# A change to a kernel

A Trainium2 kernel in Tile for eight cores. Each change is traced through the code before it is run; then its result is given, and at the end why.

## The inputs

From the reference program:

~~~python
kernel_name = 'mk_seq_preln_d1_jaxref_r4_49629d'
~~~

The reference program's inputs, by name, type and shape, before any split over the cores:

~~~text
L0_attn_x: bfloat16 [16, 512, 256]
L0_attn_wq: bfloat16 [256, 256]
L0_attn_bq: bfloat16 [256]
L0_attn_wk: bfloat16 [256, 256]
L0_attn_bk: bfloat16 [256]
L0_attn_wv: bfloat16 [256, 256]
L0_attn_bv: bfloat16 [256]
L0_attn_wbeta: bfloat16 [256, 16]
L0_attn_bbeta: bfloat16 [16]
L0_attn_wo: bfloat16 [256, 256]
L0_attn_bo: bfloat16 [256]
L0_attn_w1: bfloat16 [256, 1024]
L0_attn_b1: bfloat16 [1024]
L0_attn_w2: bfloat16 [1024, 256]
L0_attn_b2: bfloat16 [256]
L0_attn_ln1_scale: bfloat16 [256]
L0_attn_ln2_scale: bfloat16 [256]
L0_ffn_weight: bfloat16 [256, 256]
L0_ffn_disha: bfloat16 [64, 256]
~~~

## The kernel

This version passes the check below.

~~~python
import numpy as np
import ml_dtypes
import concourse.bass as bass
import concourse.tile as tile
from concourse import mybir
from concourse.kernels.custom_comms import mesh
BF = mybir.dt.bfloat16
F32 = mybir.dt.float32
I32 = mybir.dt.int32
AF = mybir.ActivationFunctionType
OP = mybir.AluOpType
AX = mybir.AxisListType
P = 128
MAGIC = float(0x5F3759DF)
LAG = 12.0
def input_shard_spec():
    return {"L0_attn_x": (("core_a", "core_b", "hbm"), None, None)}
def _consts():
    p = np.arange(P)
    c = np.zeros((P, 672), np.float32)
    c[:, 0:128] = np.eye(P)
    c[0, 128:256] = 1.0
    t = np.arange(32)
    c[:, 256:288] = (p[:, None] % 32 <= t[None, :]).astype(np.float32)
    c[:, 288:416] = (p[:, None] // 16 == p[None, :] // 16).astype(np.float32)
    tt = np.arange(16)
    c[:, 416:672] = -(tt[None, :] <= tt[:, None]).astype(np.float32).reshape(1, 256)
    f = np.zeros((P, 2), np.float32)
    f[:, 0] = (p % 32 < 16).astype(np.float32)
    f[:, 1] = (p % 32 >= 16).astype(np.float32)
    return c.astype(ml_dtypes.bfloat16), f
def kernel(tc, ins, outs):
    nc = tc.nc
    out = outs[0]
    x = ins["L0_attn_x"]
    g = {k[3:]: v for k, v in ins.items()}
    cb, cf = _consts()
    cb_d = nc.inline_tensor(cb)
    cf_d = nc.inline_tensor(cf)
    U4, H = 4, 16
    UO = (0, 2, 1, 3)
    NS = U4 * H
    from contextlib import ExitStack
    with ExitStack() as es:
        W = es.enter_context(tc.tile_pool(name="w", bufs=1))
        S = es.enter_context(tc.tile_pool(name="s", bufs=2))
        S1 = es.enter_context(tc.tile_pool(name="s1", bufs=1))
        S4 = es.enter_context(tc.tile_pool(name="s4", bufs=4))
        PB = es.enter_context(tc.tile_pool(name="pb", bufs=7, space=bass.MemoryType.PSUM))
        PZ = es.enter_context(tc.tile_pool(name="pz", bufs=1, space=bass.MemoryType.PSUM))
        def bank(dt=F32):
            n = 512 if dt == F32 else 1024
            return PB.tile([P, n], dt, name="bank", tag="bank")
        warm = W.tile([P, 1], F32, name="warm")
        nc.vector.memset(warm[:], 0.0)
        nc.scalar.activation(out=warm[:], in_=warm[:], func=AF.Gelu_apprx_tanh)
        xs = []
        for s in range(2):
            xt = W.tile([P, U4, 256], BF, name=f"x{s}")
            for b in range(2):
                (nc.sync if b == 0 else nc.scalar).dma_start(out=xt[:, 2 * b:2 * b + 2, :], in_=x[b, 256 * s:256 * s + 256].rearrange("(i p) d -> p i d", p=P))
            xs.append(xt)
            if s == 0:
                cst = W.tile([P, 672], BF, name="cst")
                nc.sync.dma_start(out=cst[:], in_=cb_d[:])
                wraw = W.tile([P, 2, 784], BF, name="wraw")
                lnb = W.tile([P, 14], BF, name="lnb")
                nc.scalar.dma_start(out=lnb[:, 0:2], in_=g["attn_ln1_scale"].rearrange("(k p) -> p k", p=P))
                for nm, o, n in (("attn_wq", 0, 256), ("attn_wk", 256, 256), ("attn_wv", 512, 256), ("attn_wbeta", 768, 16)):
                    nc.sync.dma_start(out=wraw[:, :, o:o + n], in_=g[nm].rearrange("(k p) n -> p k n", p=P))
        ident = cst[:, 0:128]
        onesrow = cst[:, 128:256]
        cmask = cst[:, 256:288]
        dmask = cst[:, 288:416]
        tmask = cst[:, 416:672]
        brow = W.tile([P, 528], BF, name="brow")
        brow2 = W.tile([P, 512], BF, name="brow2")
        nc.vector.memset(brow[:].bitcast(F32), 0.0)
        nc.gpsimd.memset(brow2[:], 0.0)
        for nm, o, n in (("attn_bk", 0, 256), ("attn_bv", 256, 256), ("attn_bbeta", 512, 16)):
            nc.scalar.dma_start(out=brow[0:1, o:o + n], in_=g[nm].rearrange("(o n) -> o n", o=1))
        nc.scalar.dma_start(out=lnb[:, 12:14], in_=g["attn_bq"].rearrange("(k p) -> p k", p=P))
        csf = W.tile([P, 2], F32, name="csf")
        nc.scalar.dma_start(out=csf[:], in_=cf_d[:])
        nc.scalar.dma_start(out=lnb[:, 2:4], in_=g["attn_ln2_scale"].rearrange("(k p) -> p k", p=P))
        nc.scalar.dma_start(out=lnb[:, 4:12], in_=g["attn_b1"].rearrange("(m p) -> p m", p=P))
        for nm, o in (("attn_bo", 0), ("attn_b2", 256)):
            nc.scalar.dma_start(out=brow2[0:1, o:o + 256], in_=g[nm].rearrange("(o n) -> o n", o=1))
        wo = W.tile([P, 2, 256], BF, name="wo")
        nc.sync.dma_start(out=wo[:], in_=g["attn_wo"].rearrange("(k p) n -> p k n", p=P))
        w1 = W.tile([P, 2, 1024], BF, name="w1")
        nc.sync.dma_start(out=w1[:], in_=g["attn_w1"].rearrange("(k p) n -> p k n", p=P))
        w2 = W.tile([P, 8, 256], BF, name="w2")
        nc.sync.dma_start(out=w2[:], in_=g["attn_w2"].rearrange("(k p) n -> p k n", p=P))
        wf = W.tile([P, 2, 256], BF, name="wf")
        nc.sync.dma_start(out=wf[:], in_=g["ffn_weight"].rearrange("(k p) n -> p k n", p=P))
        dsh = W.tile([P, 256], BF, name="dsh")
        nc.sync.dma_start(out=dsh[0:64, :], in_=g["ffn_disha"][:, :])
        nc.sync.dma_start(out=dsh[64:128, :], in_=g["ffn_disha"][:, :])
        lnf = W.tile([P, 14], F32, name="lnf")
        nc.vector.tensor_copy(out=lnf[:, 0:2], in_=lnb[:, 0:2])
        wqkv = W.tile([P, 2, 784], BF, name="wqkv")
        perm = lambda t_, o: t_[:, o:o + 16]
        for k in range(2):
            nc.vector.tensor_scalar(out=wqkv[:, k, 0:768], in0=wraw[:, k, 0:768], scalar1=lnf[:, k:k + 1], scalar2=None, op0=OP.mult)
            nc.vector.tensor_scalar(out=wqkv[:, k, 768:784].rearrange("p (j g q) -> p g j q", j=4, g=2), in0=wraw[:, k, 768:784].rearrange("p (g j q) -> p g j q", g=2, j=4), scalar1=lnf[:, k:k + 1], scalar2=None, op0=OP.mult)
        bbs = W.tile([P, 16], BF, name="bbs")
        nc.vector.tensor_copy(out=bbs[:].rearrange("p (j g q) -> p g j q", j=4, g=2), in_=brow[:, 512:528].rearrange("p (g j q) -> p g j q", g=2, j=4))
        nc.vector.tensor_copy(out=lnf[:, 2:14], in_=lnb[:, 2:14])
        Tbd = W.tile([P, NS, 128], BF, name="Tbd")
        Gbd = W.tile([P, NS, 128], BF, name="Gbd")
        Pbs = [W.tile([P, NS, 128], BF, name=f"Pb{s}") for s in range(2)]
        for t_ in (Gbd, Tbd, Pbs[0], Pbs[1]):
            nc.gpsimd.memset(t_[:].rearrange("p n t -> p (n t)").bitcast(F32), 0.0)
        def rsqrt(xin, n, tag, iters=2):
            y = S.tile([P, n], F32, name="rs_y" + tag)
            t = S.tile([P, n], F32, name="rs_t" + tag)
            nc.vector.tensor_scalar(out=y[:].bitcast(I32), in0=xin.bitcast(I32), scalar1=-0.5, scalar2=MAGIC, op0=OP.mult, op1=OP.add)
            for _ in range(iters):
                nc.vector.tensor_tensor(out=t[:], in0=xin, in1=y[:], op=OP.mult)
                nc.vector.scalar_tensor_tensor(out=t[:], in0=t[:], scalar=-0.5, in1=y[:], op0=OP.mult, op1=OP.mult)
                nc.vector.scalar_tensor_tensor(out=y[:], in0=t[:], scalar=1.5, in1=y[:], op0=OP.add, op1=OP.mult)
            return y
        state = {}
        pz = PZ.tile([P, 64], F32, name="pz")
        def front(s):
            mv = S.tile([P, U4, 2], F32, name="mv")
            for u in range(U4):
                st = S4.tile([P, 6], F32, name="st")
                nc.vector.bn_stats(out=st[:], in_=xs[s][:, u, :])
                nc.vector.bn_aggr(out=mv[:, u, :], in_=st[:])
            ve = S.tile([P, 2, U4], F32, name="ve")
            nc.vector.tensor_scalar(out=ve[:, 0, :], in0=mv[:, :, 1], scalar1=1e-5, scalar2=None, op0=OP.add)
            nc.vector.tensor_scalar(out=ve[:, 1, :], in0=mv[:, :, 1], scalar1=1.0 + 1e-6, scalar2=1e-11, op0=OP.mult, op1=OP.add)
            rs2 = rsqrt(ve[:].rearrange("p a u -> p (a u)"), 2 * U4, "a")
            rstd, rc = rs2[:, 0:U4], rs2[:, U4:2 * U4]
            x1 = W.tile([P, U4, 256], BF, name=f"x1_{s}")
            h = S1.tile([P, U4, 256], BF, name="h")
            for u in range(U4):
                nc.vector.tensor_scalar(out=h[:, u, :], in0=xs[s][:, u, :], scalar1=mv[:, u, 0:1], scalar2=rc[:, u:u + 1], op0=OP.subtract, op1=OP.mult)
                nc.gpsimd.tensor_scalar(out=x1[:, u, :], in0=xs[s][:, u, :], scalar1=mv[:, u, 0:1], scalar2=rstd[:, u:u + 1], op0=OP.subtract, op1=OP.mult)
            yield 1.5
            hT = S1.tile([P, 2, 512], BF, name="hT")
            for k in range(2):
                pt = bank(BF)
                for u in range(U4):
                    nc.tensor.transpose(pt[:, u * 128:(u + 1) * 128], h[:, u, k * 128:(k + 1) * 128], ident)
                nc.scalar.copy(out=hT[:, k, :], in_=pt[:, 0:512])
            yield 2
            KV = W.tile([P, U4, 2, 256], BF, name=f"KV{s}")
            ss = S.tile([P, U4, H], F32, name="ss")
            for u in range(U4):
                p1 = bank()
                for k in range(2):
                    nc.tensor.matmul(p1[:], lhsT=hT[:, k, u * 128:(u + 1) * 128], rhs=wqkv[:, k, 256:768], start=(k == 0), stop=False)
                nc.tensor.matmul(p1[:], lhsT=onesrow, rhs=brow[:, 0:512], start=False, stop=True)
                nc.scalar.copy(out=KV[:, u, :, :].rearrange("p a e -> p (a e)"), in_=p1[:])
                ksq = S.tile([P, 256], BF, name="ksq")
                nc.scalar.activation(out=ksq[:], in_=p1[:, 0:256], func=AF.Square)
                nc.vector.tensor_reduce(out=ss[:, u, :], in_=ksq[:].rearrange("p (h e) -> p h e", e=16), axis=AX.X, op=OP.add)
            yield 4
            pbt = bank()
            for u in range(U4):
                sl = slice(u * 16, u * 16 + 16)
                for k in range(2):
                    nc.tensor.matmul(pbt[:, sl], lhsT=hT[:, k, u * 128:(u + 1) * 128], rhs=wqkv[:, k, 768:784], start=(k == 0), stop=False)
                nc.tensor.matmul(pbt[:, sl], lhsT=onesrow, rhs=bbs[:], start=False, stop=True)
            bt = S.tile([P, NS], F32, name="bt")
            nc.scalar.activation(out=bt[:], in_=pbt[:, 0:64], func=AF.Tanh, scale=0.5)
            beta = S.tile([P, NS], BF, name="beta")
            nc.vector.tensor_scalar(out=beta[:], in0=bt[:], scalar1=0.5, scalar2=0.5, op0=OP.mult, op1=OP.add)
            ssf = ss[:].rearrange("p u h -> p (u h)")
            yk = rsqrt(ssf, NS, "k")
            nk = S.tile([P, U4, H], F32, name="nk")
            nkf = nk[:].rearrange("p u h -> p (u h)")
            nc.vector.tensor_tensor(out=nkf, in0=ssf, in1=yk[:], op=OP.mult)
            nc.vector.tensor_scalar(out=nkf, in0=nkf, scalar1=1e-6, scalar2=None, op0=OP.add)
            nc.vector.reciprocal(out=nkf, in_=nkf)
            for u in range(U4):
                kv_ = KV[:, u, 0, :].rearrange("p (h e) -> p h e", e=16)
                nc.vector.tensor_tensor(out=kv_, in0=kv_, in1=nk[:, u, :].unsqueeze(2).broadcast_to([P, H, 16]), op=OP.mult)
            yield 5
            KQT = W.tile([P, 2, 2, 512], BF, name=f"KQT{s}")
            KTm = S1.tile([P, 2, 2, 512], BF, name="KTm")
            for gi in range(2):
                pq = bank()
                for k in range(2):
                    nc.tensor.matmul(pq[:], lhsT=wqkv[:, k, gi * 128:(gi + 1) * 128], rhs=hT[:, k, :], start=(k == 0), stop=(k == 1))
                nc.scalar.activation(out=KQT[:, gi, 1, :], in_=pq[:], func=AF.Identity, bias=lnf[:, 12 + gi:13 + gi])
            pt = bank(BF)
            for gi in range(2):
                for u in range(U4):
                    nc.tensor.transpose(pt[:, gi * 512 + u * 128:gi * 512 + (u + 1) * 128], KV[:, u, 0, gi * 128:(gi + 1) * 128], ident)
            nc.scalar.copy(out=KQT[:, :, 0, :], in_=pt[:].rearrange("p (g n) -> p g n", g=2))
            for q in range(2):
                nc.vector.tensor_scalar(out=KTm[:, q, :, :], in0=KQT[:, :, 0, :], scalar1=csf[:, q:q + 1], scalar2=None, op0=OP.mult)
            yield 3
            Gc = S1.tile([P, NS, 32], BF, name="Gc")
            Pc = S1.tile([P, NS, 32], BF, name="Pc")
            for up in range(2):
                gb = [bank() for _ in range(4)]
                yield 0
                for u2 in range(2):
                    u = up * 2 + u2
                    for gq in range(4):
                        gi, q = gq // 2, gq % 2
                        for r in range(4):
                            tk = slice(u * 128 + 32 * r, u * 128 + 32 * r + 32)
                            for j in range(4):
                                sl = slice(32 * j, 32 * j + 32)
                                nc.tensor.matmul(gb[j][32 * r:32 * r + 32, (u2 * 4 + gq) * 64:(u2 * 4 + gq + 1) * 64].rearrange("p (a t) -> p a t", a=2),
                                                 lhsT=KTm[sl, q, gi, tk], rhs=KQT[sl, gi, :, tk], start=True, stop=True)
                for j in range(4):
                    src = gb[j][:].rearrange("p (u m a t) -> p u m a t", u=2, m=4, a=2)
                    dv = lambda t_: t_.rearrange("p (u j m) t -> p u j m t", u=4, j=4)[:, 2 * up:2 * up + 2, j, :, :]
                    nc.scalar.copy(out=dv(Gc[:]), in_=src[:, :, :, 0, :])
                    nc.vector.tensor_tensor(out=dv(Pc[:]), in0=src[:, :, :, 1, :], in1=cmask.unsqueeze(1).unsqueeze(1).broadcast_to([P, 2, 4, 32]), op=OP.mult)
            for r in range(4):
                nc.sync.dma_start(out=Pbs[s][32 * r:32 * r + 32, :, 32 * r:32 * r + 32], in_=Pc[32 * r:32 * r + 32, :, :])
            yield 6
            bl_p = bank(BF)
            for hf in range(2):
                sl = slice(64 * hf, 64 * hf + 64)
                nc.tensor.transpose(bl_p[sl, 0:64], beta[sl, :], cst[sl, 64 * hf:64 * hf + 64])
            nbl = S.tile([P, 4, 16], BF, name="nbl")
            nc.vector.tensor_scalar(out=nbl[:].rearrange("p u t -> p (u t)"), in0=bl_p[:, 0:64], scalar1=-1.0, scalar2=None, op0=OP.mult)
            BM = S1.tile([P, 16, 4, 16], BF, name="BM")
            for u in range(4):
                nc.gpsimd.tensor_tensor(out=BM[:, :, u, :], in0=tmask.rearrange("p (t j) -> p t j", t=16), in1=nbl[:, u, :].unsqueeze(1).broadcast_to([P, 16, 16]), op=OP.mult)
            AL = S1.tile([P, 16, 16, 4], BF, name="AL")
            for par in range(2):
                gl = bank(BF)
                for t in range(16):
                    for hf in range(2):
                        sl = slice(64 * hf, 64 * hf + 64)
                        nc.tensor.transpose(gl[sl, t * 64:(t + 1) * 64], Gc[sl, :, par * 16 + t], cst[sl, 64 * hf:64 * hf + 64])
                glv = gl[:].rearrange("p (t c q s) -> p c t q s", t=16, c=2, q=2)
                for c2 in range(2):
                    nc.vector.tensor_tensor(out=AL[:, :, :, c2 * 2 + par], in0=glv[:, c2, :, par, :], in1=nbl[:, c2 * 2 + par, :].unsqueeze(2).broadcast_to([P, 16, 16]), op=OP.mult)
            nc.gpsimd.memset(AL[:].rearrange("p t s u -> p (t s) u")[:, 0:256:17, :], 1.0)
            yield 5
            for t in range(1, 15):
                n = 15 - t
                tmp = S.tile([P, 56 * 4], BF, name="tmp")
                tv = tmp[:, 0:n * t * 4].rearrange("p (s j u) -> p s j u", s=n, j=t)
                nc.vector.tensor_tensor(out=tv, in0=AL[:, t + 1:16, t, :].unsqueeze(2).broadcast_to([P, n, t, 4]), in1=AL[:, t, 0:t, :].unsqueeze(1).broadcast_to([P, n, t, 4]), op=OP.mult)
                nc.vector.tensor_tensor(out=AL[:, t + 1:16, 0:t, :], in0=AL[:, t + 1:16, 0:t, :], in1=tv, op=OP.add)
            yield 9
            TL = S1.tile([P, 16, 4, 16], BF, name="TL")
            nc.vector.tensor_tensor(out=TL[:], in0=AL[:].rearrange("p t s u -> p t u s"), in1=BM[:], op=OP.mult)
            tp = bank(BF)
            for t in range(16):
                for hf in range(2):
                    sl = slice(64 * hf, 64 * hf + 64)
                    nc.tensor.transpose(tp[sl, t * 64:(t + 1) * 64], TL[sl, t, :, :].rearrange("p u s -> p (u s)"), cst[sl, 64 * hf:64 * hf + 64])
            Tc = S1.tile([P, NS, 2, 16], BF, name="Tc")
            for q in range(2):
                nc.scalar.activation(out=Tc[:, :, q, :], in_=tp[:].rearrange("p (t n) -> p n t", t=16), func=AF.Copy, scale=csf[:, q:q + 1])
            if s == 1:
                yield "X0"
            for r in range(4):
                nc.sync.dma_start(out=Gbd[32 * r:32 * r + 16, :, 32 * r + 16:32 * r + 32], in_=Gc[32 * r:32 * r + 16, :, 16:32])
            for r, eng in ((2, nc.scalar.copy), (0, nc.vector.tensor_copy), (3, nc.gpsimd.tensor_copy), (1, nc.vector.tensor_copy)):
                eng(out=Tbd[32 * r:32 * r + 32, :, 32 * r:32 * r + 32], in_=Tc[32 * r:32 * r + 32, :, :, :].rearrange("p n q t -> p n (q t)"))
            yield 3
            Xf = S.tile([P, U4, 2, 256], BF, name="Xf")
            hslot = lambda hh: (hh % 8) // 2 * 4 + hh // 8 * 2 + hh % 2
            cv = lambda t_, hh: t_.rearrange("p (a e) -> p a e", a=2)[:, :, hh * 16:(hh + 1) * 16]
            fl = lambda t_: t_.rearrange("p a e -> p (a e)")
            XB = S1.tile([P, 2, U4, 2, 256], BF, name="XB", tag="gt")
            X0, B1 = XB[:, 0], XB[:, 1]
            def apply(M, src, evac):
                for u in UO:
                    pa = bank()
                    for hh in range(H):
                        nc.tensor.matmul(cv(pa[:], hh), lhsT=M[:, u * 16 + hslot(hh), :], rhs=src[:, u, :, hh * 16:(hh + 1) * 16], start=True, stop=True)
                    evac(u, pa)
            apply(Tbd, KV, lambda u, pa: nc.scalar.mul(out=fl(X0[:, u]), in_=pa[:], mul=-1.0))
            yield 2
            apply(Gbd, X0, lambda u, pa: nc.vector.tensor_tensor(out=fl(B1[:, u]), in0=pa[:], in1=fl(KV[:, u]), op=OP.add))
            yield 2
            apply(Tbd, B1, lambda u, pa: nc.scalar.copy(out=fl(Xf[:, u]), in_=pa[:]))
            done.add(f"X{s}")
            yield 3
            WTn = S.tile([P, 2, 512], BF, name="WTn")
            pt = bank(BF)
            for gi in range(2):
                for u in range(U4):
                    nc.tensor.transpose(pt[:, gi * 512 + u * 128:gi * 512 + (u + 1) * 128], Xf[:, u, 0, gi * 128:(gi + 1) * 128], ident)
            nc.scalar.mul(out=WTn[:].rearrange("p g n -> p (g n)"), in_=pt[:], mul=-1.0)
            yield 2
            Fb = S1.tile([P, 8, 4, 128], BF, name="Fb")
            Dc = S1.tile([P, 8, 4, 16], BF, name="Dc")
            for i2 in range(2):
                yield 3 if i2 else 0
                fb = [bank() for _ in range(4)]
                for bg in range(4):
                    b, gi = bg // 2, bg % 2
                    gs = slice(gi * 128, gi * 128 + 128)
                    for r in range(4):
                        qs = slice(32 * r, 32 * r + 32)
                        u = b * 2 + i2
                        nc.tensor.matmul(fb[r][:, bg * 128:(bg + 1) * 128], lhsT=Xf[qs, u, 0, gs], rhs=KV[qs, u, 0, gs], start=True, stop=True)
                for r in range(4):
                    nc.vector.scalar_tensor_tensor(out=Fb[:, i2 * 4 + r, :, :], in0=fb[r][:].rearrange("p (m n) -> p m n", m=4), scalar=-1.0, in1=dmask.unsqueeze(1).broadcast_to([P, 4, 128]), op0=OP.mult, op1=OP.mult)
                db = [bank() for _ in range(4)]
                for bg in range(4):
                    b, gi = bg // 2, bg % 2
                    u = b * 2 + i2
                    for j in range(4):
                        hs = slice(gi * 128 + 32 * j, gi * 128 + 32 * j + 32)
                        for r in range(4):
                            qs = slice(32 * r, 32 * r + 32)
                            nc.tensor.matmul(db[r][32 * j:32 * j + 32, bg * 32:(bg + 1) * 32], lhsT=KV[qs, u, 0, hs], rhs=Xf[qs, u, 1, hs], start=True, stop=True)
                for r in range(4):
                    dt_ = S.tile([P, 4, 16], F32, name="dt")
                    dv = db[r][:, 0:128].rearrange("p (m a e) -> p m a e", m=4, a=2)
                    nc.scalar.activation(out=dt_[:], in_=dv[:, :, 0, :], func=AF.Copy, scale=csf[:, 0:1])
                    nc.vector.scalar_tensor_tensor(out=Dc[:, i2 * 4 + r, :, :], in0=dv[:, :, 1, :], scalar=csf[:, 1:2], in1=dt_[:], op0=OP.mult, op1=OP.add)
            state[s] = dict(x1=x1, KV=KV, KQT=KQT, Xf=Xf, WTn=WTn, Fb=Fb, Dc=Dc)
        Zall = W.tile([P, 17, 64], BF, name="Zall")
        nc.gpsimd.memset(Zall[:, 0, :], 0.0)
        def widen(s, cc):
            Zw = state[s]["Zw"]
            eng = nc.vector if cc % 2 == 0 else nc.gpsimd
            eng.tensor_tensor(out=Zw[:, cc, :, :, :], in0=Zall[:, 8 * s + cc, :].rearrange("p (m e) -> p m e", e=16).unsqueeze(2).broadcast_to([P, 4, 8, 16]),
                              in1=dmask.rearrange("p (h e) -> p h e", e=16).unsqueeze(1).broadcast_to([P, 4, 8, 16]), op=OP.mult)
        def scan(s):
            Fb, Dc = state[s]["Fb"], state[s]["Dc"]
            state[s]["Zw"] = S1.tile([P, 8, 4, 8, 16], BF, name="Zw")
            for cc in range(8):
                c = 8 * s + cc
                if c < 15:
                    nc.tensor.matmul(pz[:], lhsT=ident, rhs=Dc[:, cc, :, :].rearrange("p m e -> p (m e)"), start=(c == 0), stop=True, skip_group_check=True)
                    if c:
                        for bg in range(4):
                            nc.tensor.matmul(pz[:, bg * 16:(bg + 1) * 16], lhsT=Fb[:, cc, bg, :], rhs=Zall[:, c, bg * 16:(bg + 1) * 16], start=False, stop=True, skip_group_check=True)
                    nc.vector.tensor_copy(out=Zall[:, c + 1, :], in_=pz[:])
                if c:
                    widen(s, cc)
                yield 0.7
        def attn_out(s):
            st = state[s]
            Xf, WTn, KQT, x1, Zw = st["Xf"], st["WTn"], st["KQT"], st["x1"], st["Zw"]
            ab = S1.tile([P, U4, 256], BF, name="ab")
            sa = S.tile([P, U4], F32, name="sa")
            st["ab"], st["sa"] = ab, sa
            Uc = S1.tile([P, U4, 256], BF, name="Uc")
            ob = S1.tile([P, U4, 256], BF, name="ob")
            oT = S1.tile([P, 2, U4, 128], BF, name="oT")
            pair = lambda t_: t_.rearrange("p (b e) -> p b e", b=2)
            uv = lambda t_, i2: t_.rearrange("p (b i) e -> p b i e", b=2)[:, :, i2, :]
            for i2 in range(2):
                pu = bank()
                zs = lambda r, b, gi: Zw[:, i2 * 4 + r, b * 2 + gi, :, :].rearrange("p h e -> p (h e)")
                first = lambda r: s == 0 and i2 == 0 and r == 0
                for b in range(2):
                    u, o = b * 2 + i2, b * 256
                    nc.tensor.matmul(pu[:, o:o + 256], lhsT=ident, rhs=Xf[:, u, 1, :], start=(b == 0), stop=True, skip_group_check=True)
                for b in range(2):
                    u, o = b * 2 + i2, b * 256
                    for gi in range(2):
                        for r in range(4):
                            if not first(r):
                                nc.tensor.matmul(pu[32 * r:32 * r + 32, o + gi * 128:o + (gi + 1) * 128], lhsT=WTn[:, gi, u * 128 + 32 * r:u * 128 + 32 * r + 32], rhs=zs(r, b, gi), start=False, stop=True, skip_group_check=True)
                nc.scalar.copy(out=uv(Uc[:], i2), in_=pair(pu[:]))
                yield 1.5
                po = bank()
                z0 = s == 0 and i2 == 0
                def intra(st0):
                    for b in range(2):
                        u, o = b * 2 + i2, b * 256
                        for hh in range(H):
                            nc.tensor.matmul(po[:, o + hh * 16:o + (hh + 1) * 16], lhsT=Pbs[s][:, u * 16 + hslot_(hh), :], rhs=Uc[:, u, hh * 16:(hh + 1) * 16], start=(st0 and b == 0 and hh == 0), stop=True, skip_group_check=True)
                if z0:
                    intra(True)
                for b in range(2):
                    u, o = b * 2 + i2, b * 256
                    for gi in range(2):
                        for r in range(4):
                            if not first(r):
                                nc.tensor.matmul(po[32 * r:32 * r + 32, o + gi * 128:o + (gi + 1) * 128], lhsT=KQT[:, gi, 1, u * 128 + 32 * r:u * 128 + 32 * r + 32], rhs=zs(r, b, gi), start=(not z0 and b == 0 and gi == 0), stop=True, skip_group_check=True)
                if not z0:
                    intra(False)
                nc.vector.tensor_copy(out=uv(ob[:], i2), in_=pair(po[:]))
                yield 1.5
                pt = bank(BF)
                for b in range(2):
                    u = b * 2 + i2
                    for k in range(2):
                        nc.tensor.transpose(pt[:, (k * 2 + b) * 128:(k * 2 + b + 1) * 128], ob[:, u, k * 128:(k + 1) * 128], ident)
                for k in range(2):
                    (nc.scalar.copy if k else nc.vector.tensor_copy)(out=uv(oT[:, k], i2), in_=pair(pt[:, k * 256:(k + 1) * 256]))
                yield 1
                pa = bank()
                for b in range(2):
                    u, o = b * 2 + i2, b * 256
                    for k in range(2):
                        nc.tensor.matmul(pa[:, o:o + 256], lhsT=oT[:, k, u, :], rhs=wo[:, k, :], start=(k == 0), stop=False)
                    nc.tensor.matmul(pa[:, o:o + 256], lhsT=ident, rhs=x1[:, u, :], start=False, stop=False)
                    nc.tensor.matmul(pa[:, o:o + 256], lhsT=onesrow, rhs=brow2[:, 0:256], start=False, stop=True)
                for b in range(2):
                    u, o = b * 2 + i2, b * 256
                    junk = S.tile([P, 256], BF, name="junk")
                    nc.scalar.activation(out=junk[:], in_=pa[:, o:o + 256], func=AF.Square, accum_out=sa[:, u:u + 1])
                nc.vector.tensor_copy(out=uv(ab[:], i2), in_=pair(pa[:]))
                yield 1
        def back(s):
            st = state[s]
            ab, sa = st["ab"], st["sa"]
            ys = W.tile([P, U4, 256], BF, name=f"ys{s}")
            st["ys"] = ys
            nc.vector.tensor_scalar(out=sa[:], in0=sa[:], scalar1=1.0 / 256, scalar2=1e-6, op0=OP.mult, op1=OP.add)
            ra = rsqrt(sa[:], U4, "c")
            h2 = S1.tile([P, U4, 256], BF, name="h2")
            for u in range(U4):
                nc.vector.tensor_scalar(out=h2[:, u, :], in0=ab[:, u, :], scalar1=ra[:, u:u + 1], scalar2=None, op0=OP.mult)
            yield 3
            h2T = S1.tile([P, 2, 512], BF, name="h2T")
            for k in range(2):
                pt = bank(BF)
                for u in range(U4):
                    nc.tensor.transpose(pt[:, u * 128:(u + 1) * 128], h2[:, u, k * 128:(k + 1) * 128], ident)
                nc.scalar.copy(out=h2T[:, k, :], in_=pt[:, 0:512])
            gt = S1.tile([P, 8, 512], BF, name="gt")
            for m in range(8):
                yield 0.8
                pm = bank()
                for k in range(2):
                    nc.tensor.matmul(pm[:], lhsT=w1[:, k, m * 128:(m + 1) * 128], rhs=h2T[:, k, :], start=(k == 0), stop=(k == 1))
                nc.scalar.activation(out=gt[:, m, :], in_=pm[:], func=AF.Gelu_apprx_tanh, bias=lnf[:, 4 + m:5 + m])
            x2 = S1.tile([P, U4, 256], BF, name="x2")
            mv = S.tile([P, U4, 2], F32, name="mv2")
            for u in range(U4):
                yield 1
                pm = bank()
                for m in range(8):
                    nc.tensor.matmul(pm[:, 0:256], lhsT=gt[:, m, u * 128:(u + 1) * 128], rhs=w2[:, m, :], start=(m == 0), stop=False)
                nc.tensor.matmul(pm[:, 0:256], lhsT=ident, rhs=ab[:, u, :], start=False, stop=False)
                nc.tensor.matmul(pm[:, 0:256], lhsT=ident, rhs=xs[s][:, u, :], start=False, stop=False)
                nc.tensor.matmul(pm[:, 0:256], lhsT=onesrow, rhs=brow2[:, 256:512], start=False, stop=True)
                nc.scalar.copy(out=x2[:, u, :], in_=pm[:, 0:256])
                st6 = S4.tile([P, 6], F32, name="st6")
                nc.vector.bn_stats(out=st6[:], in_=pm[:, 0:256])
                nc.vector.bn_aggr(out=mv[:, u, :], in_=st6[:])
            v2 = S.tile([P, U4], F32, name="v2")
            nc.vector.tensor_scalar(out=v2[:], in0=mv[:, :, 1], scalar1=1e-5, scalar2=None, op0=OP.add)
            rs = rsqrt(v2[:], U4, "d")
            h3 = S1.tile([P, U4, 256], BF, name="h3")
            for u in range(U4):
                nc.vector.tensor_scalar(out=h3[:, u, :], in0=x2[:, u, :], scalar1=mv[:, u, 0:1], scalar2=rs[:, u:u + 1], op0=OP.subtract, op1=OP.mult)
            yield 3
            h3T = S1.tile([P, 2, 512], BF, name="h3T")
            for k in range(2):
                pt = bank(BF)
                for u in range(U4):
                    nc.tensor.transpose(pt[:, u * 128:(u + 1) * 128], h3[:, u, k * 128:(k + 1) * 128], ident)
                nc.vector.tensor_copy(out=h3T[:, k, :], in_=pt[:, 0:512])
            for u in range(U4):
                yield 0.8
                pf = bank()
                for k in range(2):
                    nc.tensor.matmul(pf[:, 0:256], lhsT=h3T[:, k, u * 128:(u + 1) * 128], rhs=wts["weff"][:, k, :], start=(k == 0), stop=False)
                nc.tensor.matmul(pf[:, 0:256], lhsT=ident, rhs=x2[:, u, :], start=False, stop=True)
                nc.scalar.copy(out=ys[:, u, :], in_=pf[:, 0:256])
        def gather(s, ys):
            every = (Pbs[0] if s == 0 else Tbd)[:].rearrange("p n t -> p (n t)").rearrange("p (r f) -> p r f", r=8)
            mesh.tile_mesh_allgather_device(tc, every, ys[:].rearrange("p u d -> p (u d)"), "R p f -> S p R f", replica_groups=[list(range(8))], stream=f"g{s}")
            for r in range(8):
                for b in range(2):
                    nc.sync.dma_start(out=out[2 * r + b, 256 * s:256 * s + 256].rearrange("(i p) d -> p i d", p=P), in_=every[:, r, b * 512:b * 512 + 512].rearrange("p (i d) -> p i d", i=2))
        hslot_ = lambda hh: (hh % 8) // 2 * 4 + hh // 8 * 2 + hh % 2
        wts = {}
        done = set()
        def weight_prep():
            for k in range(2):
                nc.vector.tensor_scalar(out=w1[:, k, :], in0=w1[:, k, :], scalar1=lnf[:, 2 + k:3 + k], scalar2=None, op0=OP.mult)
            wts["weff"] = weff = W.tile([P, 2, 256], BF, name="weff")
            pw = bank(BF)
            for ko in range(2):
                for kd in range(2):
                    nc.tensor.transpose(pw[:, kd * 256 + ko * 128:kd * 256 + ko * 128 + 128], wf[:, ko, kd * 128:(kd + 1) * 128], ident)
            nc.vector.tensor_tensor(out=weff[:], in0=pw[:, 0:512].rearrange("p (k n) -> p k n", k=2), in1=dsh[:].unsqueeze(1).broadcast_to([P, 2, 256]), op=OP.add)
        def stream(s):
            yield from front(s)
            if s == 1:
                yield "scan0"
            yield from scan(s)
            done.add(f"scan{s}")
            yield from attn_out(s)
            if s == 0:
                weight_prep()
            yield from back(s)
            gather(s, state[s]["ys"])
        clock = [0.0, LAG]
        live = [stream(0), stream(1)]
        need = [None, None]
        while any(live):
            k = min((k for k in range(2) if live[k] and (need[k] is None or need[k] in done)), key=lambda k: clock[k])
            if need[k] is not None:
                clock[k], need[k] = max(clock), None
            try:
                v = next(live[k])
                if isinstance(v, str):
                    need[k] = v
                else:
                    clock[k] += v
            except StopIteration:
                live[k] = None
~~~

## The check

Each version is built for the chip and then run in the instruction-level simulator with its race detector on. The run must end, and the outputs must be finite and agree with the reference within bounds. A version can fail by a data race, a semaphore race, a deadlock, NaN or inf, wrong values, a read of memory that it has not written, or a refusal by the build. The simulator fills memory that was never written with NaN and refuses most reads of bytes that still belong to an earlier tile. Tile gives a tile its slot at its first write; tiles of one tag take their slots in the order in which the code first writes them, while other ready work may be reordered; a deadlock over slots is found when the kernel is built.

## Change 1, to the kernel above

~~~diff
--- before.py
+++ after.py
@@ -12,7 +12,7 @@
 AX = mybir.AxisListType
 P = 128
 MAGIC = float(0x5F3759DF)
-LAG = 12.0
+LAG = 9.0
 def input_shard_spec():
     return {"L0_attn_x": (("core_a", "core_b", "hbm"), None, None)}
 def _consts():
@@ -139,7 +139,7 @@
             for u in range(U4):
                 nc.vector.tensor_scalar(out=h[:, u, :], in0=xs[s][:, u, :], scalar1=mv[:, u, 0:1], scalar2=rc[:, u:u + 1], op0=OP.subtract, op1=OP.mult)
                 nc.gpsimd.tensor_scalar(out=x1[:, u, :], in0=xs[s][:, u, :], scalar1=mv[:, u, 0:1], scalar2=rstd[:, u:u + 1], op0=OP.subtract, op1=OP.mult)
-            yield 1.5
+            yield 0
             hT = S1.tile([P, 2, 512], BF, name="hT")
             for k in range(2):
                 pt = bank(BF)
@@ -158,7 +158,7 @@
                 ksq = S.tile([P, 256], BF, name="ksq")
                 nc.scalar.activation(out=ksq[:], in_=p1[:, 0:256], func=AF.Square)
                 nc.vector.tensor_reduce(out=ss[:, u, :], in_=ksq[:].rearrange("p (h e) -> p h e", e=16), axis=AX.X, op=OP.add)
-            yield 4
+            yield 6
             pbt = bank()
             for u in range(U4):
                 sl = slice(u * 16, u * 16 + 16)
@@ -179,7 +179,7 @@
             for u in range(U4):
                 kv_ = KV[:, u, 0, :].rearrange("p (h e) -> p h e", e=16)
                 nc.vector.tensor_tensor(out=kv_, in0=kv_, in1=nk[:, u, :].unsqueeze(2).broadcast_to([P, H, 16]), op=OP.mult)
-            yield 5
+            yield 12
             KQT = W.tile([P, 2, 2, 512], BF, name=f"KQT{s}")
             KTm = S1.tile([P, 2, 2, 512], BF, name="KTm")
             for gi in range(2):
@@ -194,12 +194,12 @@
             nc.scalar.copy(out=KQT[:, :, 0, :], in_=pt[:].rearrange("p (g n) -> p g n", g=2))
             for q in range(2):
                 nc.vector.tensor_scalar(out=KTm[:, q, :, :], in0=KQT[:, :, 0, :], scalar1=csf[:, q:q + 1], scalar2=None, op0=OP.mult)
-            yield 3
+            yield 15
             Gc = S1.tile([P, NS, 32], BF, name="Gc")
             Pc = S1.tile([P, NS, 32], BF, name="Pc")
             for up in range(2):
                 gb = [bank() for _ in range(4)]
-                yield 0
+                yield 15 + 3 * up
                 for u2 in range(2):
                     u = up * 2 + u2
                     for gq in range(4):
@@ -217,7 +217,7 @@
                     nc.vector.tensor_tensor(out=dv(Pc[:]), in0=src[:, :, :, 1, :], in1=cmask.unsqueeze(1).unsqueeze(1).broadcast_to([P, 2, 4, 32]), op=OP.mult)
             for r in range(4):
                 nc.sync.dma_start(out=Pbs[s][32 * r:32 * r + 32, :, 32 * r:32 * r + 32], in_=Pc[32 * r:32 * r + 32, :, :])
-            yield 6
+            yield 22
             bl_p = bank(BF)
             for hf in range(2):
                 sl = slice(64 * hf, 64 * hf + 64)
@@ -238,14 +238,14 @@
                 for c2 in range(2):
                     nc.vector.tensor_tensor(out=AL[:, :, :, c2 * 2 + par], in0=glv[:, c2, :, par, :], in1=nbl[:, c2 * 2 + par, :].unsqueeze(2).broadcast_to([P, 16, 16]), op=OP.mult)
             nc.gpsimd.memset(AL[:].rearrange("p t s u -> p (t s) u")[:, 0:256:17, :], 1.0)
-            yield 5
+            yield 27
             for t in range(1, 15):
                 n = 15 - t
                 tmp = S.tile([P, 56 * 4], BF, name="tmp")
                 tv = tmp[:, 0:n * t * 4].rearrange("p (s j u) -> p s j u", s=n, j=t)
                 nc.vector.tensor_tensor(out=tv, in0=AL[:, t + 1:16, t, :].unsqueeze(2).broadcast_to([P, n, t, 4]), in1=AL[:, t, 0:t, :].unsqueeze(1).broadcast_to([P, n, t, 4]), op=OP.mult)
                 nc.vector.tensor_tensor(out=AL[:, t + 1:16, 0:t, :], in0=AL[:, t + 1:16, 0:t, :], in1=tv, op=OP.add)
-            yield 9
+            yield 37
             TL = S1.tile([P, 16, 4, 16], BF, name="TL")
             nc.vector.tensor_tensor(out=TL[:], in0=AL[:].rearrange("p t s u -> p t u s"), in1=BM[:], op=OP.mult)
             tp = bank(BF)
@@ -262,7 +262,7 @@
                 nc.sync.dma_start(out=Gbd[32 * r:32 * r + 16, :, 32 * r + 16:32 * r + 32], in_=Gc[32 * r:32 * r + 16, :, 16:32])
             for r, eng in ((2, nc.scalar.copy), (0, nc.vector.tensor_copy), (3, nc.gpsimd.tensor_copy), (1, nc.vector.tensor_copy)):
                 eng(out=Tbd[32 * r:32 * r + 32, :, 32 * r:32 * r + 32], in_=Tc[32 * r:32 * r + 32, :, :, :].rearrange("p n q t -> p n (q t)"))
-            yield 3
+            yield 42
             Xf = S.tile([P, U4, 2, 256], BF, name="Xf")
             hslot = lambda hh: (hh % 8) // 2 * 4 + hh // 8 * 2 + hh % 2
             cv = lambda t_, hh: t_.rearrange("p (a e) -> p a e", a=2)[:, :, hh * 16:(hh + 1) * 16]
@@ -276,23 +276,23 @@
                         nc.tensor.matmul(cv(pa[:], hh), lhsT=M[:, u * 16 + hslot(hh), :], rhs=src[:, u, :, hh * 16:(hh + 1) * 16], start=True, stop=True)
                     evac(u, pa)
             apply(Tbd, KV, lambda u, pa: nc.scalar.mul(out=fl(X0[:, u]), in_=pa[:], mul=-1.0))
-            yield 2
+            yield 44
             apply(Gbd, X0, lambda u, pa: nc.vector.tensor_tensor(out=fl(B1[:, u]), in0=pa[:], in1=fl(KV[:, u]), op=OP.add))
-            yield 2
+            yield 46
             apply(Tbd, B1, lambda u, pa: nc.scalar.copy(out=fl(Xf[:, u]), in_=pa[:]))
             done.add(f"X{s}")
-            yield 3
+            yield 49
             WTn = S.tile([P, 2, 512], BF, name="WTn")
             pt = bank(BF)
             for gi in range(2):
                 for u in range(U4):
                     nc.tensor.transpose(pt[:, gi * 512 + u * 128:gi * 512 + (u + 1) * 128], Xf[:, u, 0, gi * 128:(gi + 1) * 128], ident)
             nc.scalar.mul(out=WTn[:].rearrange("p g n -> p (g n)"), in_=pt[:], mul=-1.0)
-            yield 2
+            yield 50
             Fb = S1.tile([P, 8, 4, 128], BF, name="Fb")
             Dc = S1.tile([P, 8, 4, 16], BF, name="Dc")
             for i2 in range(2):
-                yield 3 if i2 else 0
+                yield 50 + 4 * i2
                 fb = [bank() for _ in range(4)]
                 for bg in range(4):
                     b, gi = bg // 2, bg % 2
@@ -338,7 +338,7 @@
                     nc.vector.tensor_copy(out=Zall[:, c + 1, :], in_=pz[:])
                 if c:
                     widen(s, cc)
-                yield 0.7
+                yield 57 + 0.8 * cc
         def attn_out(s):
             st = state[s]
             Xf, WTn, KQT, x1, Zw = st["Xf"], st["WTn"], st["KQT"], st["x1"], st["Zw"]
@@ -364,7 +364,7 @@
                             if not first(r):
                                 nc.tensor.matmul(pu[32 * r:32 * r + 32, o + gi * 128:o + (gi + 1) * 128], lhsT=WTn[:, gi, u * 128 + 32 * r:u * 128 + 32 * r + 32], rhs=zs(r, b, gi), start=False, stop=True, skip_group_check=True)
                 nc.scalar.copy(out=uv(Uc[:], i2), in_=pair(pu[:]))
-                yield 1.5
+                yield 61 + 5 * i2
                 po = bank()
                 z0 = s == 0 and i2 == 0
                 def intra(st0):
@@ -383,7 +383,7 @@
                 if not z0:
                     intra(False)
                 nc.vector.tensor_copy(out=uv(ob[:], i2), in_=pair(po[:]))
-                yield 1.5
+                yield 62.5 + 5 * i2
                 pt = bank(BF)
                 for b in range(2):
                     u = b * 2 + i2
@@ -391,7 +391,7 @@
                         nc.tensor.transpose(pt[:, (k * 2 + b) * 128:(k * 2 + b + 1) * 128], ob[:, u, k * 128:(k + 1) * 128], ident)
                 for k in range(2):
                     (nc.scalar.copy if k else nc.vector.tensor_copy)(out=uv(oT[:, k], i2), in_=pair(pt[:, k * 256:(k + 1) * 256]))
-                yield 1
+                yield 64 + 5 * i2
                 pa = bank()
                 for b in range(2):
                     u, o = b * 2 + i2, b * 256
@@ -404,7 +404,7 @@
                     junk = S.tile([P, 256], BF, name="junk")
                     nc.scalar.activation(out=junk[:], in_=pa[:, o:o + 256], func=AF.Square, accum_out=sa[:, u:u + 1])
                 nc.vector.tensor_copy(out=uv(ab[:], i2), in_=pair(pa[:]))
-                yield 1
+                yield 65 + 5 * i2
         def back(s):
             st = state[s]
             ab, sa = st["ab"], st["sa"]
@@ -415,7 +415,7 @@
             h2 = S1.tile([P, U4, 256], BF, name="h2")
             for u in range(U4):
                 nc.vector.tensor_scalar(out=h2[:, u, :], in0=ab[:, u, :], scalar1=ra[:, u:u + 1], scalar2=None, op0=OP.mult)
-            yield 3
+            yield 72
             h2T = S1.tile([P, 2, 512], BF, name="h2T")
             for k in range(2):
                 pt = bank(BF)
@@ -424,7 +424,7 @@
                 nc.scalar.copy(out=h2T[:, k, :], in_=pt[:, 0:512])
             gt = S1.tile([P, 8, 512], BF, name="gt")
             for m in range(8):
-                yield 0.8
+                yield 73 + 0.8 * m
                 pm = bank()
                 for k in range(2):
                     nc.tensor.matmul(pm[:], lhsT=w1[:, k, m * 128:(m + 1) * 128], rhs=h2T[:, k, :], start=(k == 0), stop=(k == 1))
@@ -432,7 +432,7 @@
             x2 = S1.tile([P, U4, 256], BF, name="x2")
             mv = S.tile([P, U4, 2], F32, name="mv2")
             for u in range(U4):
-                yield 1
+                yield 80 + u
                 pm = bank()
                 for m in range(8):
                     nc.tensor.matmul(pm[:, 0:256], lhsT=gt[:, m, u * 128:(u + 1) * 128], rhs=w2[:, m, :], start=(m == 0), stop=False)
@@ -449,7 +449,7 @@
             h3 = S1.tile([P, U4, 256], BF, name="h3")
             for u in range(U4):
                 nc.vector.tensor_scalar(out=h3[:, u, :], in0=x2[:, u, :], scalar1=mv[:, u, 0:1], scalar2=rs[:, u:u + 1], op0=OP.subtract, op1=OP.mult)
-            yield 3
+            yield 86
             h3T = S1.tile([P, 2, 512], BF, name="h3T")
             for k in range(2):
                 pt = bank(BF)
@@ -457,7 +457,7 @@
                     nc.tensor.transpose(pt[:, u * 128:(u + 1) * 128], h3[:, u, k * 128:(k + 1) * 128], ident)
                 nc.vector.tensor_copy(out=h3T[:, k, :], in_=pt[:, 0:512])
             for u in range(U4):
-                yield 0.8
+                yield 87 + 0.8 * u
                 pf = bank()
                 for k in range(2):
                     nc.tensor.matmul(pf[:, 0:256], lhsT=h3T[:, k, u * 128:(u + 1) * 128], rhs=wts["weff"][:, k, :], start=(k == 0), stop=False)
@@ -492,18 +492,20 @@
                 weight_prep()
             yield from back(s)
             gather(s, state[s]["ys"])
-        clock = [0.0, LAG]
+        off = [0.0, LAG]
+        clock = list(off)
         live = [stream(0), stream(1)]
         need = [None, None]
         while any(live):
             k = min((k for k in range(2) if live[k] and (need[k] is None or need[k] in done)), key=lambda k: clock[k])
             if need[k] is not None:
-                clock[k], need[k] = max(clock), None
+                need[k] = None
+                off[k] += max(0.0, clock[1 - k] - clock[k])
             try:
                 v = next(live[k])
                 if isinstance(v, str):
                     need[k] = v
                 else:
-                    clock[k] += v
+                    clock[k] = off[k] + v
             except StopIteration:
                 live[k] = None
~~~

### Trace

1. The diff, hunk by hunk.
 - `LAG` goes from 12.0 to 9.0. It is the start value of stream 1's clock.
 - In `front`, the yields become 0, (2 unchanged), 6, 12, 15, `15 + 3 * up`, 22, 27, 37, 42, 44, 46, 49, 50 and `50 + 4 * i2`. They decide how the two streams' uses of the `S1` tags `h`, `hT`, `KTm`, `Gc`, `Pc`, `BM`, `AL`, `TL`, `Tc`, `gt`, `Fb`, `Dc` and of the 7-slot PSUM tag `bank` interleave.
 - In `scan`, `yield 57 + 0.8 * cc`. It touches the order around `Zw`, `pz`, `Zall`, `Fb`, `Dc`.
 - In `attn_out`, 61, 62.5, 64, 65, each plus `5 * i2`. It touches `ab`, `Uc`, `ob`, `oT`, `Zw`.
 - In `back`, 72, `73 + 0.8 * m`, `80 + u`, 86, `87 + 0.8 * u`. It touches `h2`, `h2T`, `gt`, `x2`, `h3`, `h3T`.
 - The driver loop has a new `off`, and `clock[k] = off[k] + v` replaces `clock[k] += v`. A satisfied need adds the gap between the clocks to `off[k]`. No shape, operand, engine or semaphore line changes, so only the issue order of the two generators can matter.

2. Meaning of the new clock. A yielded number is now the absolute start time of the next piece, shifted by `off`. The loop runs the live stream with the smaller clock, and on a tie `min` over `range(2)` returns stream 0. The unchanged `yield 2` after `hT` is consistent as an absolute value between 0 and 6.

3. First trips, stream 0 (off 0).
 - At 0: stats, `h`, `x1_0`; yields 0.
 - At 0: `hT` is written; yields 2.
 - At 2: `KV0`, four `p1` banks; yields 6.
 - At 6: `pbt`, `beta`, `nk`, scaling of `KV0`; yields 12.
 The clocks are then [12, 9], so stream 1 runs next.

4. Stream 1 (off 9).
 - At 9: stats, `h`, `x1_1`; yields 0, clock 9.
 - At 9, still below 12: `pt = bank(BF)` twice, eight transposes, `nc.scalar.copy(out=hT[:, k, :], ...)`; yields 2, clock 11.
 - At 11, still below 12: `KV1` with four `p1` banks and `lhsT=hT[:, k, ...]`; yields 6, clock 15.
 Only then does stream 0 run at 12, with the piece that builds `KQT`.

5. Question for `h`: does stream 1 write it while stream 0 still has a read to issue? Stream 0's last reads of `h` are the transposes of its `hT` piece at time 0, before stream 1's writes at 9. The slot is released by work already in the code order, so this closes.

6. Question for `hT`: has stream 0 issued its last read before stream 1's first write? The tile is `hT = S1.tile([P, 2, 512], BF, name="hT")`, and `S1` has `bufs=1`, so the two streams share one slot. Stream 0 still reads it in the piece at 12: `nc.tensor.matmul(pq[:], lhsT=wqkv[:, k, gi * 128:(gi + 1) * 128], rhs=hT[:, k, :], ...)`. Stream 1's copy into its own `hT` came at 9. The last read of the old tile is therefore issued after the first write of the new one. The suspicion stays open.

7. Can reordering rescue this? Stream 1's copy must wait until the slot is released, and the release depends on every accessor of the old tile, including stream 0's `pq` matmuls. Those matmuls have their data: `wqkv` and the old `hT` are ready. What they need is a `bank` slot for `pq`.
 Tiles of one tag are first written in code order. The `bank` order here is: stream 0's `pt`, `pt`, `p1` x4, `pbt`; stream 1's `pt`, `pt`, `p1` x4; then stream 0's `pq`, `pq`, `pt`. So `pq` cannot be first written until stream 1's four `p1` are.
 Each of those `p1` has as its first write a matmul with `lhsT=hT[:, k, u * 128:(u + 1) * 128]`, which reads stream 1's new `hT`.

8. The cycle. The new `hT` copy waits for release of the old `hT`. That release waits for stream 0's `pq` matmuls. The first write of `pq` waits behind stream 1's first `p1` write in tag `bank`. That `p1` matmul waits for the new `hT` copy. No edge can be satisfied by work outside the loop: a free bank does not help, because the order within the tag, not the number of slots, blocks `pq`. Stream 1's two `pt` banks also stay held until their copies to `hT`. Nothing depends on timing.

9. Comparison with the old numbers. Before, stream 0 reached 1.5, 3.5, 7.5 and then 12.5, while stream 1 began at 12 and yielded 1.5, giving 13.5. Stream 0's `KQT` piece ran at 12.5, ahead of stream 1's `hT` at 13.5. The old order issued the last read first; the new one reverses exactly that pair. The smaller `LAG` and the `yield 0` both push the same way.

10. Later places, briefly, with `off[1]` still 9.
 - `KTm`, `Gc` and `Pc`: stream 0's last `KTm` read is at 18, stream 1's write at 21. Stream 0's `Pc` DMAs at 18 and `AL` transposes of `Gc` at 22 precede stream 1's first writes at 24, but the `Gbd` DMAs from `Gc` come at 37. Stream 1's `Gc` copies are at 24 and 27, so a second inversion exists: stream 0's `Gc` is still to be read at 37. The intervening stream 0 pieces also take banks after stream 1's, so this place is suspect too.
 - `AL`: stream 1 writes it at 31, while stream 0 reads it in `TL` at 37. This is another inversion on a one-slot tag.

11. A check of step 10 against the old order. There, stream 0 reached `Gc` at 15.5, `AL` at 21.5, substitution at 26.5 and `TL` at 35.5; stream 1 reached `Gc` at 27.5 and `AL` at 33.5. So those inversions are not new in kind, and they did not stop the passing version: stream 0's remaining work there could proceed. They are not counted as separate faults. The `hT` loop differs because the blocked tile feeds the very `bank` tiles that precede `pq`.

12. Around the needs. X0 is added in stream 0's piece at 46, which wins the tie with stream 1's 46. `off[1]` then becomes 9 + (49 - 46) = 12. Stream 1's `Fb` writes at 62 follow stream 0's last scan step at 61.8. Stream 0's last `Zw` reads at 66 win the tie against stream 1's 66, so stream 1's `Zw` writes follow. These close, by the smaller clock or by the tie rule.

13. Weighing. The `hT`/`bank` cycle is met in the first pieces, is independent of timing, and is a slot cycle that the build looks for. No value, NaN or race question is reached before it. The forecast is a deadlock over slots, found when the kernel is built.

Verdict before the run: it deadlocks (chance of passing: 7 in 100).

### Result

The version deadlocked.

~~~text
concourse.bass_interp.DeadlockException: Deadlock detected!
Tile hT_329 (needed by I-335, InstTensorCopy from kernel.py::148) is waiting for a slot of tag 'hT' (without tag= or offset=, a tile's tag is its name) of pool 's1' (bufs=1); all of that tag's slots are held by hT_213.
If the tiles on a line above must be live at the same time, raise bufs= for their tag or give some of them another tag.
Core 0, ins I-345, InstMatmult from kernel.py::155 deadlocked waiting for instruction I-335, InstTensorCopy from kernel.py::148 to complete in instruction I-345
Core 0, ins I-346, InstMatmult from kernel.py::155 deadlocked waiting for instruction I-341, InstTensorCopy from kernel.py::148 to complete in instruction I-346
Core 0, ins I-346, InstMatmult from kernel.py::155 deadlocked waiting for instruction I-345, InstMatmult from kernel.py::155 to start in instruction I-346
Core 0, ins I-347, InstMatmult from kernel.py::156 deadlocked waiting for instruction I-346, InstMatmult from kernel.py::155 to start in instruction I-347
Core 0, ins I-348, InstTensorCopy from kernel.py::157 deadlocked waiting for instruction I-347, InstMatmult from kernel.py::156 to complete in instruction I-348
Core 0, ins I-350, InstActivation from kernel.py::159 deadlocked waiting for instruction I-348, InstTensorCopy from kernel.py::157 to start in instruction I-350
Core 0, ins I-351, InstTensorReduce from kernel.py::160 deadlocked waiting for instruction I-350, InstActivation from kernel.py::159 to complete in instruction I-351
Core 0, ins I-353, InstMatmult from kernel.py::155 deadlocked waiting for instruction I-345, InstMatmult from kernel.py::155 to start in instruction I-353
Core 0, ins I-354, InstMatmult from kernel.py::155 deadlocked waiting for instruction I-341, InstTensorCopy from /
~~~

## Trying a fix

Steps 6 to 8 found this fault. `hT_329`, written by I-335, is stream 1's tile, and `hT_213`, holding the one slot, is stream 0's; the waiting I-345 is a `p1` matmul. A repair must put stream 1's `hT` piece behind stream 0's `KQT` piece at 12.

~~~diff
--- before.py
+++ after.py
@@ -140,5 +140,5 @@
                 nc.vector.tensor_scalar(out=h[:, u, :], in0=xs[s][:, u, :], scalar1=mv[:, u, 0:1], scalar2=rc[:, u:u + 1], op0=OP.subtract, op1=OP.mult)
                 nc.gpsimd.tensor_scalar(out=x1[:, u, :], in0=xs[s][:, u, :], scalar1=mv[:, u, 0:1], scalar2=rstd[:, u:u + 1], op0=OP.subtract, op1=OP.mult)
-            yield 0
+            yield 3
             hT = S1.tile([P, 2, 512], BF, name="hT")
             for k in range(2):
~~~

Stream 1's `hT` piece moves to 9 + 3 = 12, where the tie gives stream 0's `pq` matmuls first; `LAG` stays 9. Later inversions remain: `Gc` until the `Gbd` DMAs, `AL` and `BM` until `TL`, and `ab` at 77.5 against stream 0's reads at 80 to 83. None needs a bank whose writer depends on the blocked tile; `ab` holds two of seven banks. A miscounted piece is the main risk, so passing is likely. Chance of passing: 86 in 100.

The patched version passed the check.

The pass confirms that the cycle over `hT` is gone; no chip ran the patched version. It cures the fault for the check. Stream 1 gives up running its `hT` and `KV1` pieces before stream 0's `KQT` piece, though its first piece still starts at 9. "A repair must put stream 1's `hT` piece behind stream 0's" is too strong: issuing the `pq` loop at 6, before stream 1 starts, is another place the code shows.

## Why change 1 failed

The rule is that tiles of one tag are first written in the order in which the code writes them, as the check states. The last reads of a one-slot tile, or work they depend on, must therefore not have to wait behind tiles of another tag whose first writes need the next tile. Before the change the clocks protected these lines: stream 0's `pq` loop ran at 12.5, ahead of stream 1's `hT` copy at 13.5.

On a chip. The build stops while the instructions are being ordered, so no program exists and nothing reaches a chip.

The trace in hindsight. Steps 6 to 8 decided it, and they hold.

Step 10's numbers stand: with `15 + 3 * up` at `up` 1, the second half and the `Pc` DMAs after it run at 18 in stream 0, and stream 1's `Gc` copies run at 24 and 27. Its "The intervening stream 0 pieces also take banks after stream 1's" is false as a ground for suspicion: between 24 and 37 stream 0 runs only the substitution at 27, which takes no bank, and in the piece at 37 neither the `Gbd` DMAs from `Gc` nor the `TL` product that reads `AL` needs one.

Step 12's "Stream 1's `Fb` writes at 62" stands: 12 + 50, with stream 0's last scan step starting at 57 + 0.8 * 6 = 61.8. Step 12 leaves out `ab`, which stream 1 first writes at 77.5, while stream 0 still reads it at 80 to 83. Those reads go into `pm` banks, and no tile before them in tag `bank` has a first write that needs stream 1's `ab`.

The pass settles step 10's doubt about `Gc` and `AL`: the patched version keeps both inversions, and the one on `ab` too.

To carry over. When a change reorders two interleaved generators that share a one-slot tag, look for a last read of the old tile that is traced after the other's first write. Such an inversion alone is no fault; it deadlocks where that read, or work it depends on, must wait behind a tile of another tag whose first write needs the new tile.
